# A change to a kernel

A Trainium2 kernel in raw Bass. Each change is traced through the code before it is run; then its result is given, and at the end why.

## The inputs

The reference program's inputs, by name, type and shape:

~~~text
L0_attn_x: float32 [1, 2048, 128]
L0_attn_Wqkv: float32 [128, 384]
L0_attn_bqkv: float32 [384]
L0_attn_Wout: float32 [128, 128]
L0_attn_bout: float32 [128]
L0_ffn_fast_b: float32 [16, 16]
L0_ffn_w_fc: float32 [512, 128]
L0_ffn_w_proj: float32 [128, 512]
L0_ffn_u: float32 [512, 16]
L0_ffn_v: float32 [16, 128]
L0_ffn_gate: float32 []
L1_attn_Wq: float32 [128, 128]
L1_attn_Wk: float32 [128, 128]
L1_attn_Wv: float32 [128, 128]
L1_attn_Wo: float32 [128, 128]
L1_ffn_wq: float32 [128, 128]
L1_ffn_wk: float32 [128, 128]
L1_ffn_wv: float32 [128, 128]
L1_ffn_wo: float32 [128, 128]
L1_ffn_w_router: float32 [128, 8]
L1_ffn_wg: float32 [8, 128, 384]
L1_ffn_wu: float32 [8, 128, 384]
L1_ffn_wd: float32 [8, 384, 128]
L1_ffn_g1: float32 [128]
L1_ffn_g2: float32 [128]
~~~

## The kernel

This version passes the check below. Parts that the changes do not touch are left out, as marked.

~~~python
from contextlib import ExitStack
import numpy as np
import concourse.bass as bass
from concourse import mybir
P = 128
S = 2048
T = S // P
H, D = 16, 8
HQ = 4
NQ = H // HQ
CH = 512
NC = S // CH
TC = CH // P
E = 8
HID = 384
HC = HID // P
F0 = 512
RANK = 16
STACK = 8 * D
KROWS = 96
Q_PARTS = (0, 1, 2, 0, 1, 2, 0, 1)
K_PARTS = (0, 0, 0, 1, 1, 1, 2, 2)
SM_SCALE = float(1.0 / np.sqrt(D))
F32 = mybir.dt.float32
BF16 = mybir.dt.bfloat16
ALU = mybir.AluOpType
ACT = mybir.ActivationFunctionType
AX = mybir.AxisListType
PAIR_OF_ONES = float(np.array([0x3F803F80], np.uint32).view(np.float32)[0])
FLOOR = -3.0e38
MASKED = -1.0e30
GROUPS = [(c, t) for c in range(NC) for t in range(TC * (c + 1))]
NG = len(GROUPS)
DIAG = [k for k, (c, t) in enumerate(GROUPS) if t >= TC * c]
LAST = [max(k for k, (c, t) in enumerate(GROUPS) if c == cc) for cc in range(NC)]
ALONE, PAIRED = 6, 3
RING = 4
def first_pass_order():
    order, late = [], []
    for cq in range(NC):
        for n, (g, i, kc) in enumerate((g, i, kc) for g in range(HQ) for i in range(TC) for kc in range(cq + 1)):
            if n == 4:
                order += late
            order.append(("max", cq, g, i, kc))
        late = [("turn", cq)]
    return order + late
UNITS = first_pass_order()
NU = len(UNITS)
LEAD = 45
RATE = 6
def first_pass_steps():
    steps = [[] for _ in range(NG)]
    for u in range(LEAD, NU - 1):
        steps[(u - LEAD) // RATE].append((0, u))
    k = (NU - 2 - LEAD) // RATE + 1
    steps[k].append((0, NU - 1))
    left = NG - 1 - k
    for u in range(LEAD):
        steps[k + 1 + u * left // LEAD].append((1, u))
    return steps
STEPS = first_pass_steps()
STAGED = 16 * (len(Q_PARTS) + len(K_PARTS) + 1)
assert NG % RING == 0
def first_bank(u, alone):
    return u % (ALONE if alone else PAIRED)
def first_free(u):
    return u + 1 + (1 if u < NU % PAIRED else 0)
class Chain:
    def __init__(self, eng, sem):
        self.eng, self.sem, self.n = eng, sem, 0
    def then(self, ins):
        self.n += 1
        ins.then_inc(self.sem, 1)
        self.eng.wait_ge(self.sem, self.n)
class Core:
    def __init__(self, nc, ctx):
        self.nc, self.ctx = nc, ctx
    def sb(self, name, shape, dt=F32):
        return self.ctx.enter_context(self.nc.sbuf_tensor(name, shape, dt))
    def sem(self, name):
        return self.ctx.enter_context(self.nc.semaphore(name))
    def dram(self, name, shape, dt):
        return self.nc.dram_tensor(name, shape, dt, kind="Internal").ap()
def fresh(eng, value, most):
    if value is None or isinstance(value, int):
        return value
    with eng.register() as reg:
        eng.reg_mov(reg, value)
        return eng.snap(reg, min_val=0, max_val=most)
def wait_apart(eng, sem, value, ticks):
    eng.wait_ge(sem, value)
    eng.sem_inc(ticks, 1)
def load(nc, core, tag, pairs):
    landed = core.sem(f"{tag}_landed")
    with nc.Block() as block:
        @block.sync
        def _(sp):
            for dst, src in pairs[0::2]:
                sp.dma_start(dst, src).then_inc(landed, 16)
            sp.wait_ge(landed, 16 * len(pairs))
        @block.scalar
        def _(act):
            for dst, src in pairs[1::2]:
                act.dma_start(dst, src).then_inc(landed, 16)
def constants(nc, core, c):
    made = core.sem("const_made")
    with nc.Block() as block:
        @block.gpsimd
        def _(pool):
            ch = Chain(pool, made)
            for name, word in (("qs", 0.0), ("ks", PAIR_OF_ONES)):
                ch.then(pool.memset(c[name][STACK:KROWS].rearrange("p a h t -> p (a h t)").bitcast(F32), word))
            ch.then(pool.memset(c["ident"][:], 0.0))
            ch.then(pool.memset(c["identb"][:], 0.0))
            ch.then(pool.memset(c["future"][:], 0.0))
            ch.then(pool.affine_select(out=c["ident"][:], in_=c["ident"][:], compare_op=ALU.not_equal, fill=1.0,
                                       base=0, pattern=[[-1, P]], channel_multiplier=1))
            ch.then(pool.affine_select(out=c["identb"][:], in_=c["identb"][:], compare_op=ALU.not_equal, fill=1.0,
                                       base=0, pattern=[[-1, P]], channel_multiplier=1))
            ch.then(pool.affine_select(out=c["future"][:], in_=c["future"][:], compare_op=ALU.is_ge, fill=MASKED,
                                       base=0, pattern=[[-1, P]], channel_multiplier=1))
def norm_transpose(nc, core, ps, ident, tag, src, tok, cols, rms_gain=None, eps=1e-5):
    st = core.sb(f"{tag}_st", [P, T, 6])
    mv = core.sb(f"{tag}_mv", [P, T, 2])
    var = core.sb(f"{tag}_var", [P, T])
    root = core.sb(f"{tag}_root", [P, T])
    rstd = core.sb(f"{tag}_rstd", [P, T])
    chain = core.sem(f"{tag}_chain")
    var_ready, root_ready = core.sem(f"{tag}_var"), core.sem(f"{tag}_root")
    tok_ready, transposed, moved = core.sem(f"{tag}_tok"), core.sem(f"{tag}_tr"), core.sem(f"{tag}_moved")
    with nc.Block() as block:
        @block.vector
        def _(dve):
            ch = Chain(dve, chain)
            for t in range(T):
                last = dve.bn_stats(st[:, t, :], src[:, t, :])
            ch.then(last)
            for t in range(T):
                last = dve.bn_aggr(mv[:, t, :], st[:, t, :])
            ch.then(last)
            if rms_gain is None:
                dve.tensor_scalar(var[:], mv[:, :, 1], eps, None, ALU.add).then_inc(var_ready, 1)
            else:
                ch.then(dve.tensor_tensor(var[:], mv[:, :, 0], mv[:, :, 0], ALU.mult))
                dve.scalar_tensor_tensor(out=var[:], in0=mv[:, :, 1], scalar=eps, in1=var[:],
                                         op0=ALU.add, op1=ALU.add).then_inc(var_ready, 1)
            dve.wait_ge(root_ready, 1)
            ch.then(dve.reciprocal(rstd[:], root[:]))
            for t in range(T):
                if rms_gain is None:
                    dve.tensor_scalar(tok[:, t, :], src[:, t, :], mv[:, t, 0:1], rstd[:, t:t + 1],
                                      ALU.subtract, ALU.mult).then_inc(tok_ready, 1)
                else:
                    dve.scalar_tensor_tensor(out=tok[:, t, :], in0=src[:, t, :], scalar=rstd[:, t:t + 1],
                                             in1=rms_gain[:], op0=ALU.mult, op1=ALU.mult).then_inc(tok_ready, 1)
        @block.scalar
        def _(act):
            act.wait_ge(var_ready, 1)
            act.activation(root[:], var[:], ACT.Sqrt).then_inc(root_ready, 1)
            for n in range(NC):
                act.wait_ge(transposed, n + 1)
                act.copy(cols[:, n * CH:(n + 1) * CH], ps[:, n, :]).then_inc(moved, 1)
        @block.tensor
        def _(pe):
            for t in range(T):
                pe.wait_ge(tok_ready, t + 1)
                ins = pe.transpose(ps[:, t // TC, (t % TC) * P:(t % TC + 1) * P], tok[:, t, :], ident[:])
                if t % TC == TC - 1:
                    ins.then_inc(transposed, 1)
def split_parts(dve, ch, src, parts, rest):
    ch.then(dve.tensor_copy(parts[:, 0, :], src))
    ch.then(dve.tensor_tensor(rest, src, parts[:, 0, :], ALU.subtract))
    ch.then(dve.tensor_copy(parts[:, 1, :], rest))
    ch.then(dve.tensor_tensor(rest, rest, parts[:, 1, :], ALU.subtract))
    return dve.tensor_copy(parts[:, 2, :], rest)
def project_values(pe, ps, cols, wv, ready, free, v):
    for n in range(NC):
        for i in range(TC):
            t = n * TC + i
            ins = pe.matmul(ps[:, 4 + n, i * P:(i + 1) * P], cols[:, t * P:(t + 1) * P], wv, start=True, stop=True)
        ins.then_inc(ready, 1)
def qkv_plain(nc, core, ps, tag, cols, wqkv, bias, bias_v, values, parts_dram):
    flat = core.sb(f"{tag}_qk", [P, 2, S])
    rest = core.sb(f"{tag}_rest", [P, S])
    parts = core.sb(f"{tag}_parts", [P, 2, 3, S], BF16)
    biask = core.sb(f"{tag}_biask", [P, 1])
    mm, moved, chain = core.sem(f"{tag}_mm"), core.sem(f"{tag}_moved"), core.sem(f"{tag}_chain")
    vmm, kb, split, stored = core.sem(f"{tag}_vmm"), core.sem(f"{tag}_kb"), core.sem(f"{tag}_split"), core.sem(f"{tag}_stored")
    with nc.Block() as block:
        @block.tensor
        def _(pe):
            for x in range(2):
                for n in range(NC):
                    if x:
                        pe.wait_ge(moved, n + 1)
                    pe.matmul(ps[:, n, :], wqkv[:, x * P:(x + 1) * P], cols[:, n * CH:(n + 1) * CH],
                              start=True, stop=True).then_inc(mm, 1)
            project_values(pe, ps, cols, wqkv[:, 2 * P:3 * P], vmm, None, None)
        @block.scalar
        def _(act):
            act.wait_ge(kb, 1)
            for x in range(2):
                for n in range(NC):
                    act.wait_ge(mm, x * NC + n + 1)
                    act.activation(flat[:, x, n * CH:(n + 1) * CH], ps[:, n, :], ACT.Identity,
                                   bias=(biask[:] if x else bias[:, 0:1]),
                                   scale=(SM_SCALE if x else 1.0)).then_inc(moved, 1)
        @block.vector
        def _(dve):
            ch = Chain(dve, chain)
            dve.tensor_scalar(biask[:], bias[:, 1:2], SM_SCALE, None, ALU.mult).then_inc(kb, 1)
            for x in range(2):
                dve.wait_ge(moved, NC * (x + 1))
                split_parts(dve, ch, flat[:, x, :], parts[:, x], rest[:]).then_inc(split, 1)
            for n in range(NC):
                dve.wait_ge(vmm, n + 1)
                dve.tensor_tensor(values[:, n * TC:(n + 1) * TC, :],
                                  ps[:, 4 + n, :].rearrange("p (a b) -> p a b", a=TC),
                                  bias_v[:].rearrange("p (o b) -> p o b", o=1).to_broadcast([P, TC, P]), ALU.add)
        @block.sync
        def _(sp):
            for x in range(2):
                sp.wait_ge(split, x + 1)
                sp.dma_start(parts_dram[x].rearrange("a p t -> p a t"), parts[:, x]).then_inc(stored, 16)
            sp.wait_ge(stored, 32)
def qkv_rope(nc, core, ps, tag, cols, wq, wqr, wk, wkr, wv, cos, sin, values, finish, k_scale, parts_dram=None,
             out=None):
    flat = out if out is not None else core.sb(f"{tag}_qk", [P, 2, S])
    turn = core.sb(f"{tag}_turn", [P, S])
    mm, used, chain = core.sem(f"{tag}_mm"), core.sem(f"{tag}_used"), core.sem(f"{tag}_chain")
    vmm, split, stored = core.sem(f"{tag}_vmm"), core.sem(f"{tag}_split"), core.sem(f"{tag}_stored")
    vmoved = core.sem(f"{tag}_vmoved")
    parts = core.sb(f"{tag}_parts", [P, 2, 3, S], BF16) if parts_dram is not None else None
    with nc.Block() as block:
        @block.tensor
        def _(pe):
            for x, (w, wr) in enumerate(((wq, wqr), (wk, wkr))):
                for n in range(NC):
                    u = x * NC + n
                    if u >= 2:
                        pe.wait_ge(used, 2 * (u - 1))
                    for y, ww in enumerate((w, wr)):
                        ins = pe.matmul(ps[:, 2 * (u % 2) + y, :], ww, cols[:, n * CH:(n + 1) * CH],
                                        start=True, stop=True)
                    ins.then_inc(mm, 1)
            project_values(pe, ps, cols, wv, vmm, None, None)
        @block.vector
        def _(dve):
            ch = Chain(dve, chain)
            for x in range(2):
                s = k_scale if x else 1.0
                for n in range(NC):
                    u = x * NC + n
                    sl = slice(n * CH, (n + 1) * CH)
                    dve.wait_ge(mm, u + 1)
                    dve.scalar_tensor_tensor(out=flat[:, x, sl], in0=ps[:, 2 * (u % 2), :], scalar=s,
                                             in1=cos[:, sl], op0=ALU.mult, op1=ALU.mult).then_inc(used, 1)
                    dve.scalar_tensor_tensor(out=turn[:, sl], in0=ps[:, 2 * (u % 2) + 1, :], scalar=s,
                                             in1=sin[:, sl], op0=ALU.mult, op1=ALU.mult).then_inc(used, 1)
                dve.wait_ge(used, 2 * NC * (x + 1))
                ch.then(dve.tensor_tensor(flat[:, x, :], flat[:, x, :], turn[:], ALU.add))
                if finish == "relu":
                    ch.then(dve.tensor_scalar(flat[:, x, :], flat[:, x, :], 0.0, None, ALU.max))
                else:
                    split_parts(dve, ch, flat[:, x, :], parts[:, x], turn[:]).then_inc(split, 1)
                    dve.wait_ge(split, x + 1)
        @block.scalar
        def _(act):
            for n in range(NC):
                act.wait_ge(vmm, n + 1)
                act.copy(values[:, n * TC:(n + 1) * TC, :],
                         ps[:, 4 + n, :].rearrange("p (a b) -> p a b", a=TC)).then_inc(vmoved, 1)
        if parts_dram is not None:
            @block.sync
            def _(sp):
                for x in range(2):
                    sp.wait_ge(split, x + 1)
                    sp.dma_start(parts_dram[x].rearrange("a p t -> p a t"), parts[:, x]).then_inc(stored, 16)
                sp.wait_ge(stored, 32)
def attention(nc, core, ps, tag, parts_dram, values, c, ctxu, scratch):
    qs, ks = c["qs"], c["ks"]
    probs = core.sb(f"{tag}_probs", [P, RING, HQ, CH])
    vq = core.sb(f"{tag}_vq", [P, T, HQ, 32])
    RC = HQ * TC
    part_max = core.sb(f"{tag}_pmax", [P, NC, RC, NC])
    neg_max = core.sb(f"{tag}_nmax", [P, NC, RC])
    max_parts = core.sb(f"{tag}_mparts", [P, NC, 2, RC], BF16)
    max_rows = core.sb(f"{tag}_mrows", [2 * RC, NC, P], BF16)
    dens = core.sb(f"{tag}_dens", [P, HQ * S // P])
    rdens = core.sb(f"{tag}_rdens", [P, HQ * S // P])
    rrows = core.sb(f"{tag}_rrows", [P, S])
    nothing = core.sb(f"{tag}_nothing", [P, 8])
    qs2 = qs[:].rearrange("p a h t -> p (a h t)")
    ks2 = ks[:].rearrange("p a h t -> p (a h t)")
    ctx2 = ctxu[:].rearrange("p a t -> p (a t)")
    QB = HQ * S
    max_dram, den_dram, rden_dram = scratch
    prepared, ticks, ticks_pool = core.sem(f"{tag}_prepared"), core.sem(f"{tag}_ticks"), core.sem(f"{tag}_ticks_pool")
    with nc.Block() as block:
        @block.vector
        def _(dve):
            dve.memset(part_max[:], FLOOR)
            dve.memset(ctxu[:, 0, :], 1.0)
            dve.memset(vq[:], 0.0).then_inc(prepared, 1)
            dve.wait_ge(prepared, 1)
            dve.memset(vq[:, :, :, D:D + 1], 1.0)
    staged = core.sem(f"{tag}_staged")
    v_placed = core.sem(f"{tag}_v_placed")
    a_scored = core.sem(f"{tag}_a_scored")
    a_free = core.sem(f"{tag}_a_free")
    neg_ready = core.sem(f"{tag}_neg_ready")
    chain = core.sem(f"{tag}_chain")
    rows_ready = core.sem(f"{tag}_rows_ready")
    max_stored = core.sem(f"{tag}_max_stored")
    max_loaded = core.sem(f"{tag}_max_loaded")
    b_scored = core.sem(f"{tag}_b_scored")
    exped = core.sem(f"{tag}_exped")
    masked = core.sem(f"{tag}_masked")
    pv_done = core.sem(f"{tag}_pv_done")
    ctx_moved = core.sem(f"{tag}_ctx_moved")
    den_out, den_in = core.sem(f"{tag}_den_out"), core.sem(f"{tag}_den_in")
    rden_made, rden_out = core.sem(f"{tag}_rden_made"), core.sem(f"{tag}_rden_out")
    rden_in, scaled = core.sem(f"{tag}_rden_in"), core.sem(f"{tag}_scaled")
    B0, O0 = 3, 7
    with nc.Block() as block:
        @block.sync
        def _(sp):
            def stage(j, buf):
                for x, (stack, which) in enumerate(((qs2, Q_PARTS), (ks2, K_PARTS))):
                    for r, part in enumerate(which):
                        sp.dma_start(
                            stack[r * D:(r + 1) * D, bass.ds(buf * QB, QB)].rearrange("d (h t) -> d h t", h=HQ),
                            parts_dram[x, part, bass.ds(j * HQ * D, HQ * D), :].rearrange("(h d) t -> d h t", h=HQ)
                        ).then_inc(staged, 16)
                sp.dma_start(qs2[STACK:STACK + 2, bass.ds(buf * QB, QB)],
                             qs2[STACK + 2:STACK + 4, bass.ds(buf * QB, QB)]).then_inc(staged, 16)
            def maxima(j, buf, cq):
                sp.wait_ge(rows_ready, j * NC + cq + 1)
                sp.dma_start(max_dram[bass.ds(j, 1), cq].rearrange("o r q -> (o r) q"),
                             max_rows[:, cq, :]).then_inc(max_stored, 16)
                sp.wait_ge(max_stored, j * 16 * NC + 16 * (NC + cq + 1))
                sp.dma_start(qs[STACK:STACK + 2, bass.ds(buf, 1), :, cq * CH:(cq + 1) * CH],
                             max_dram[bass.ds(j, 1), cq].rearrange("o (a g i) q -> a o g (i q)", a=2, g=HQ)
                             ).then_inc(max_loaded, 16)
            def normalise(j):
                sp.wait_ge(ctx_moved, j * NC + 1)
                sp.dma_start(den_dram[bass.ds(j, 1)].rearrange("o g t -> (o g) t"),
                             ctx2[D:P:32, bass.ds(j * S, S)]).then_inc(den_out, 16)
                sp.wait_ge(den_out, j * 16 + 16)
                sp.dma_start(dens[:], den_dram[bass.ds(j, 1)].rearrange("o g (a b) -> (o g a) b", b=HQ * S // P)
                             ).then_inc(den_in, 16)
                sp.wait_ge(rden_made, j + 1)
                sp.dma_start(rden_dram[bass.ds(j, 1)].rearrange("o g (a b) -> (o g a) b", b=HQ * S // P),
                             rdens[:]).then_inc(rden_out, 16)
                sp.wait_ge(rden_out, j * 16 + 16)
                sp.wait_ge(scaled, j + 1)
                for g in range(HQ):
                    sp.dma_start(rrows[32 * g:32 * g + 32, :],
                                 rden_dram[bass.ds(j, 1), g, :].to_broadcast([32, S])).then_inc(rden_in, 16)
            def body(j, ahead):
                maxima(j, j % 2, 1)
                if ahead:
                    sp.wait_ge(pv_done, j * NG + RING)
                    stage(j + 1, (j + 1) % 2)
                normalise(j)
                maxima(j, j % 2, 2)
                maxima(j, j % 2, 3)
                if ahead:
                    maxima(j + 1, (j + 1) % 2, 0)
            stage(0, 0)
            maxima(0, 0, 0)
            with sp.Fori(0, NQ - 1) as j:
                body(j, True)
            body(NQ - 1, False)
            normalise(NQ)
        @block.tensor
        def _(pe):
            def first_unit(j, buf, u, alone):
                kind, cq = UNITS[u][:2]
                bank = first_bank(u, alone)
                if alone:
                    if u >= ALONE:
                        pe.wait_ge(a_free, u - ALONE + 1 + PAIRED)
                elif kind == "turn":
                    wait_apart(pe, a_free, j * NU + first_free(u), ticks)
                else:
                    pe.wait_ge(a_free, j * NU + first_free(u))
                if kind == "turn":
                    wait_apart(pe, neg_ready, j * NC + cq + 1, ticks)
                    pe.transpose(ps[0:2 * RC, bank, 0:P // 2].bitcast(BF16),
                                 max_parts[:, cq].rearrange("p a r -> p (a r)"), c["identb"][:]).then_inc(a_scored, 1)
                    return
                _, _, g, i, kc = UNITS[u]
                diagonal = kc == cq
                w = P * (i + 1) if diagonal else CH
                ins = pe.matmul(ps[:, bank, 0:w], qs2[0:KROWS, bass.ds(buf * QB + g * S + cq * CH + i * P, P)],
                                ks2[0:KROWS, bass.ds(buf * QB + g * S + kc * CH, w)], start=True, stop=not diagonal)
                if diagonal:
                    ins = pe.matmul(ps[:, bank, w - P:w], c["identb"][:], c["future"][:], start=False, stop=True)
                ins.then_inc(a_scored, 1)
            def scores(j, buf, k, heads):
                cq, t = GROUPS[k]
                skip = max(0, t - TC * cq) * P
                for g in heads:
                    pe.wait_ge(exped, j * HQ * NG + HQ * k + g + 1)
                    pe.matmul(ps[:, B0 + g, skip:CH], ks2[0:KROWS, bass.ds(buf * QB + g * S + t * P, P)],
                              qs2[0:KROWS, bass.ds(buf * QB + g * S + cq * CH + skip, CH - skip)],
                              start=True, stop=True).then_inc(b_scored, 1)
            def product(j, k):
                cq, t = GROUPS[k]
                skip = max(0, t - TC * cq) * P
                pe.wait_ge(exped, j * HQ * NG + HQ * k + 2 * HQ)
                if k in DIAG:
                    pe.wait_ge(masked, j * len(DIAG) + DIAG.index(k) + 1)
                if t == 0:
                    pe.wait_ge(ctx_moved, j * NC + cq + 1)
                for g in range(HQ):
                    ins = pe.matmul(ps[32 * g:32 * g + 32, O0, skip:CH], vq[:, t, g, :],
                                    probs[:, k % RING, g, skip:CH], start=(t == 0), stop=(k == LAST[cq]),
                                    skip_group_check=True)
                ins.then_inc(pv_done, 1)
            def first_pass_alone():
                pe.wait_ge(staged, STAGED)
                for u in range(LEAD):
                    first_unit(0, 0, u, True)
                pe.wait_ge(a_free, LEAD + PAIRED)
            def both_passes(j, bufb, bufa, ahead):
                pe.wait_ge(v_placed, j + 1)
                entered = False
                for k in range(NG):
                    bufb, bufa = fresh(pe, bufb, 1), fresh(pe, bufa, 1)
                    share = [(n, u) for n, u in STEPS[k] if ahead or not n]
                    def some(n):
                        for on, u in share[:n]:
                            first_unit(j + on, bufa if on else bufb, u, False)
                        del share[:n]
                    if share and share[0][0] and not entered:
                        pe.wait_ge(staged, (j + 2) * STAGED)
                        entered = True
                    if GROUPS[k][1] == 0:
                        pe.wait_ge(max_loaded, j * 16 * NC + 16 * (GROUPS[k][0] + 1))
                    for heads in ((0,), (1,), (2,), (3,)):
                        some(1)
                        scores(j, bufb, k, heads)
                    some(1)
                    if k:
                        product(j, k - 1)
                    some(len(share))
                product(j, NG - 1)
            first_pass_alone()
            with pe.Fori(0, NQ - 1) as j:
                both_passes(j, j % 2, (j + 1) % 2, True)
            both_passes(NQ - 1, (NQ - 1) % 2, None, False)
        @block.scalar
        def _(act):
            def body(j):
                for k, (cq, t) in enumerate(GROUPS):
                    skip = max(0, t - TC * cq) * P
                    act.wait_ge(pv_done, j * NG + k + 1)
                    for g in range(HQ):
                        act.wait_ge(b_scored, j * HQ * NG + HQ * k + g + 1)
                        act.activation(probs[:, k % RING, g, skip:CH], ps[:, B0 + g, skip:CH],
                                       ACT.Exp).then_inc(exped, 1)
            with act.Fori(0, NQ) as j:
                body(j)
        @block.gpsimd
        def _(pool):
            def mask(j, n):
                k = DIAG[n]
                cq, t = GROUPS[k]
                skip = (t - TC * cq) * P
                tri = probs[:, k % RING, :, skip:skip + P]
                wait_apart(pool, exped, j * HQ * NG + HQ * k + 2 * HQ, ticks_pool)
                pool.affine_select(out=tri, in_=tri, compare_op=ALU.is_ge, fill=0.0, base=0,
                                   pattern=[[0, HQ], [1, P]], channel_multiplier=-1).then_inc(masked, 1)
            def scale(j):
                pool.wait_ge(rden_in, j * 64 + 64)
                ctx = ctx2[:, bass.ds(j * S, S)]
                pool.tensor_tensor(ctx, ctx, rrows[:], ALU.mult).then_inc(scaled, 1)
            pool.memset(nothing[:, 0:1], 0.0).then_inc(scaled, 1)
            with pool.Fori(0, NQ) as j:
                for n in range(len(DIAG)):
                    mask(j, n)
                    if n == 3 * TC - 1:
                        scale(j)
            scale(NQ)
        @block.vector
        def _(dve):
            def place_values(j):
                dve.tensor_copy(vq[:, :, :, 0:D],
                                values[:].rearrange("p t (q d) -> p q t d", d=HQ * D)[:, bass.ds(j, 1)]
                                .rearrange("p o t (h d) -> p (o t) h d", h=HQ)).then_inc(v_placed, 1)
            def first_unit(j, alone, u):
                kind, cq = UNITS[u][:2]
                bank = first_bank(u, alone)
                dve.wait_ge(a_scored, j * NU + u + 1)
                if kind == "turn":
                    dve.wait_ge(max_stored, j * 16 * NC + 16 * (cq + 1))
                    dve.tensor_copy(max_rows[:, cq, :], ps[0:2 * RC, bank, 0:P // 2].bitcast(BF16)
                                    ).then_inc(rows_ready, 1)
                    dve.wait_ge(rows_ready, j * NC + cq + 1)
                    dve.memset(nothing[:, 1:2], 0.0).then_inc(a_free, 1)
                    return
                _, _, g, i, kc = UNITS[u]
                w = P * (i + 1) if kc == cq else CH
                dve.tensor_reduce(part_max[:, cq, g * TC + i, kc:kc + 1], ps[:, bank, 0:w], AX.X,
                                  ALU.max).then_inc(a_free, 1)
                if (g, i, kc) == (HQ - 1, TC - 1, cq):
                    dve.wait_ge(a_free, j * NU + u + 1 + PAIRED)
                    dve.tensor_reduce(neg_max[:, cq, :], part_max[:, cq], AX.X, ALU.max, negate=True
                                      ).then_inc(chain, 1)
                    dve.wait_ge(chain, j * 2 * NC + 2 * cq + 1)
                    dve.tensor_copy(max_parts[:, cq, 0, :], neg_max[:, cq, :]).then_inc(chain, 1)
                    dve.wait_ge(chain, j * 2 * NC + 2 * cq + 2)
                    dve.tensor_tensor(max_parts[:, cq, 1, :], neg_max[:, cq, :], max_parts[:, cq, 0, :],
                                      ALU.subtract).then_inc(neg_ready, 1)
            def move_context(j, cq):
                dve.wait_ge(pv_done, j * NG + LAST[cq] + 1 + RING)
                dve.tensor_copy(ctx2[:, bass.ds(j * S + S + cq * CH, CH)], ps[:, O0, :]
                                ).then_inc(ctx_moved, 1)
            def reciprocals(j):
                dve.wait_ge(den_in, j * 16 + 16)
                dve.reciprocal(rdens[:], dens[:]).then_inc(rden_made, 1)
            def body(j, ahead):
                for k in range(NG):
                    for cq in range(NC - 1):
                        if k == LAST[cq] + 2:
                            move_context(j, cq)
                    if k == 3:
                        reciprocals(j)
                    for n, u in STEPS[k]:
                        if ahead or not n:
                            first_unit(j + n, False, u)
                move_context(j, NC - 1)
            dve.memset(nothing[:, 2:3], 0.0).then_inc(a_free, PAIRED)
            dve.memset(nothing[:, 3:4], 0.0).then_inc(exped, HQ)
            dve.memset(nothing[:, 4:5], 0.0).then_inc(pv_done, RING)
            dve.memset(nothing[:, 5:6], 0.0).then_inc(ctx_moved, 1)
            dve.memset(nothing[:, 6:7], 0.0).then_inc(max_stored, 16 * NC)
            place_values(0)
            for u in range(LEAD):
                first_unit(0, True, u)
            with dve.Fori(0, NQ - 1) as j:
                body(j, True)
                place_values(j + 1)
            body(NQ - 1, False)
            reciprocals(NQ)
def project_context(nc, core, ps, tag, ctxu, wo, base, out):
    done, chain = core.sem(f"{tag}_done"), core.sem(f"{tag}_read")
    with nc.Block() as block:
        @block.tensor
        def _(pe):
            for n in range(NC):
                for i in range(TC):
                    t = n * TC + i
                    for q in range(NQ):
                        ins = pe.matmul(ps[:, n, i * P:(i + 1) * P], ctxu[:, 1 + q, t * P:(t + 1) * P], wo[:, q, :],
                                        start=(q == 0), stop=(q == NQ - 1))
                ins.then_inc(done, 1)
        @block.vector
        def _(dve):
            for n in range(NC):
                dve.wait_ge(done, n + 1)
                sl = slice(n * TC, (n + 1) * TC)
                dve.tensor_tensor(out[:, sl, :], ps[:, n, :].rearrange("p (a b) -> p a b", a=TC), base[:, sl, :],
                                  ALU.add).then_inc(chain, 1)
def ffn0_weights(nc, core, ps, ident, w_fc, w_proj, fbT, v, uT, gate, fcT, projT):
    G = F0 // P
    sums = core.sb("f0_sums", [P, G + 1])
    scale = core.sb("f0_scale", [P, G + 1])
    half = core.sb("f0_half", [P, 2, G + 1])
    tern = core.sb("f0_tern", [P, 2, F0])
    low = core.sb("f0_low", [P, 2, F0])
    m1 = core.sb("f0_m1", [RANK, P])
    chain, made, small = core.sem("f0_chain"), core.sem("f0_made"), core.sem("f0_small")
    turned, m1_moved, lowrank = core.sem("f0_turned"), core.sem("f0_m1_moved"), core.sem("f0_lowrank")
    wide = [w_fc[:].rearrange("p a b -> p (a b)"), w_proj[:]]
    with nc.Block() as block:
        @block.vector
        def _(dve):
            ch = Chain(dve, chain)
            ch.then(dve.tensor_reduce(sums[:, 0:G], w_fc[:], AX.X, ALU.add, apply_absolute_value=True))
            ch.then(dve.tensor_reduce(sums[:, G:G + 1], w_proj[:], AX.X, ALU.add, apply_absolute_value=True))
            ch.then(dve.tensor_scalar(scale[:, 0:G], sums[:, 0:G], 1.0 / P, 1e-5, ALU.mult, ALU.max))
            ch.then(dve.tensor_scalar(scale[:, G:], sums[:, G:], 1.0 / F0, 1e-5, ALU.mult, ALU.max))
            ch.then(dve.tensor_scalar(half[:, 0, :], scale[:], 0.5, None, ALU.mult))
            ch.then(dve.tensor_scalar(half[:, 1, :], scale[:], -0.5, None, ALU.mult))
            for x in range(2):
                for g in range(G):
                    s = g if x == 0 else G
                    sl = slice(g * P, (g + 1) * P)
                    w = wide[x][:, sl]
                    ch.then(dve.tensor_scalar(tern[:, x, sl], w, half[:, 0, s:s + 1], None, ALU.is_gt))
                    ch.then(dve.tensor_scalar(low[:, x, sl], w, half[:, 1, s:s + 1], None, ALU.is_lt))
                    ch.then(dve.tensor_tensor(tern[:, x, sl], tern[:, x, sl], low[:, x, sl], ALU.subtract))
                    ch.then(dve.tensor_tensor(tern[:, x, sl], tern[:, x, sl], w, ALU.subtract))
                    ch.then(dve.tensor_tensor(tern[:, x, sl], tern[:, x, sl], w, ALU.add))
                    dve.tensor_scalar(tern[:, x, sl], tern[:, x, sl], scale[:, s:s + 1], None,
                                      ALU.mult).then_inc(made, 1)
            dve.wait_ge(small, 1)
            dve.tensor_copy(m1[:], ps[0:RANK, 2, 0:P]).then_inc(m1_moved, 1)
            dve.wait_ge(turned, 1)
            dve.tensor_copy(projT[:].rearrange("p a b -> p (a b)"), ps[:, 1, :])
            ch.then(dve.tensor_copy(fcT[:], ps[:, 0, :]))
            dve.wait_ge(lowrank, 1)
            ch.then(dve.scalar_tensor_tensor(out=fcT[:], in0=ps[:, 3, :], scalar=gate[:, 0:1], in1=fcT[:],
                                             op0=ALU.mult, op1=ALU.add))
        @block.tensor
        def _(pe):
            pe.matmul(ps[0:RANK, 2, 0:P], fbT[:], v[:], start=True, stop=True).then_inc(small, 1)
            for x in range(2):
                for g in range(G):
                    pe.wait_ge(made, x * G + g + 1)
                    ins = pe.transpose(ps[:, x, g * P:(g + 1) * P], tern[:, x, g * P:(g + 1) * P], ident[:])
            ins.then_inc(turned, 1)
            pe.wait_ge(m1_moved, 1)
            pe.matmul(ps[:, 3, :], m1[:], uT[:], start=True, stop=True).then_inc(lowrank, 1)
def ffn0(nc, core, ps, cols, fcT, projT, acc):
    G = F0 // P
    relu = core.sb("ffn0_relu", [P, 2, G, CH])
    up, relued, squared, down, added = (core.sem(f"ffn0_{n}") for n in ("up", "relued", "squared", "down", "added"))
    with nc.Block() as block:
        @block.tensor
        def _(pe):
            for n in range(NC + 1):
                if n < NC:
                    for g in range(G):
                        if n:
                            pe.wait_ge(relued, (n - 1) * G + g + 1)
                        pe.matmul(ps[:, g, :], fcT[:, g * P:(g + 1) * P], cols[:, n * CH:(n + 1) * CH],
                                  start=True, stop=True).then_inc(up, 1)
                if n:
# ... lines 633 to 642 left out
        def _(act):
            for n in range(NC):
                if n >= 2:
                    act.wait_ge(down, n - 1)
                for g in range(G):
                    act.wait_ge(up, n * G + g + 1)
                    act.activation(relu[:, n % 2, g, :], ps[:, g, :], ACT.Relu).then_inc(relued, 1)
        @block.vector
        def _(dve):
            for n in range(NC + 1):
                if n < NC:
                    dve.wait_ge(relued, (n + 1) * G)
                    dve.tensor_tensor(relu[:, n % 2], relu[:, n % 2], relu[:, n % 2], ALU.mult).then_inc(squared, 1)
                if n:
                    m = n - 1
                    sl = slice(m * TC, (m + 1) * TC)
                    dve.wait_ge(down, n)
                    dve.tensor_tensor(acc[:, sl, :], ps[:, 4 + m % 2, :].rearrange("p (a b) -> p a b", a=TC),
                                      acc[:, sl, :], ALU.add).then_inc(added, 1)
def linear_attention(nc, core, ps, ident, qk, values, wo, blocks, acc):
# ... lines 663 to 672 left out
    with nc.Block() as block:
        @block.tensor
        def _(pe):
# ... lines 676 to 687 left out
            for n in range(NC):
                if n >= 1:
                    pe.wait_ge(normed, n)
                pe.matmul(ps[:, 6, :], kden[:], qk[:, 0, n * CH:(n + 1) * CH], start=True, stop=True)
                pe.matmul(ps[:, 7, :], vk[:], qk[:, 0, n * CH:(n + 1) * CH], start=True, stop=True).then_inc(applied, 1)
            for n in range(NC):
                pe.wait_ge(normed, n + 1)
# ... lines 695 to 699 left out
        def _(act):
            for n in range(NC):
                act.wait_ge(turned, n + 1)
                act.copy(ktok[:, n * TC:(n + 1) * TC, :],
                         ps[:, n, :].rearrange("p (a b) -> p a b", a=TC)).then_inc(moved, 1)
        @block.vector
        def _(dve):
# ... lines 707 to 712 left out
            for n in range(NC):
                sl = slice(n * CH, (n + 1) * CH)
                dve.wait_ge(applied, n + 1)
                ch.then(dve.tensor_scalar(den[:, sl], ps[:, 6, :], 1e-6, None, ALU.add))
# ... lines 717 to 723 left out
def route(nc, core, ps, cols, w_router, order, combine):
    shape = [P, T, E]
    logits, left, pick, first, second, ex = (core.sb(f"rt_{n}", shape) for n in
                                             ("logits", "left", "pick", "first", "second", "ex"))
    best = core.sb("rt_best", [P, T])
    rank = core.sb("rt_rank", [P, T])
# ... lines 730 to 732 left out
    def wide(x):
        return x[:].rearrange("p (t o) -> p t o", o=1).to_broadcast(shape)
    with nc.Block() as block:
        @block.tensor
        def _(pe):
            for t in range(T):
                ins = pe.matmul(ps[:, 0, t * E:(t + 1) * E], cols[:, t * P:(t + 1) * P], w_router[:], start=True, stop=True)
            ins.then_inc(scored, 1)
        @block.vector
        def _(dve):
            ch = Chain(dve, chain)
            def one_hot(values, top, out):
                ch.then(dve.tensor_reduce(top[:], values[:], AX.X, ALU.max))
                ch.then(dve.tensor_tensor(pick[:], values[:], wide(top), ALU.is_equal))
                ch.then(dve.tensor_tensor(pick[:], pick[:], order[:], ALU.mult))
                ch.then(dve.tensor_reduce(rank[:], pick[:], AX.X, ALU.max))
                ch.then(dve.tensor_tensor(out[:], order[:], wide(rank), ALU.is_equal))
            dve.wait_ge(scored, 1)
            ch.then(dve.tensor_copy(logits[:], ps[:, 0, 0:T * E].rearrange("p (t e) -> p t e", e=E)))
            one_hot(logits, best, first)
            ch.then(dve.scalar_tensor_tensor(out=left[:], in0=first[:], scalar=FLOOR, in1=logits[:],
                                             op0=ALU.mult, op1=ALU.add))
            one_hot(left, best2, second)
            dve.tensor_tensor(ex[:], logits[:], wide(best), ALU.subtract).then_inc(shifted, 1)
            ch.then(dve.tensor_tensor(first[:], first[:], second[:], ALU.add))
# ... lines 758 to 763 left out
        def _(act):
            act.wait_ge(shifted, 1)
            act.activation(ex[:], ex[:], ACT.Exp).then_inc(exped, 1)
def experts(nc, core, ps, cols, wg, wu, wd, combine, acc):
    silu = core.sb("moe_silu", [P, 2, CH])
    act_ = core.sb("moe_act", [P, 2, HC, CH])
    names = ("gu", "silued", "mixed", "down", "added")
    gu, silued, mixed, down, added = (core.sem(f"moe_{n}") for n in names)
    W_UNIT = NC * HC
# ... lines 773 to 777 left out
    with nc.Block() as block:
        def weights(b):
            return wcur[:, b, 0:HID], wcur[:, b, HID:2 * HID], wcur[:, b, 2 * HID:]
        @block.tensor
        def _(pe):
            def expert(e, half):
                wgn, wun, _ = weights(half)
                pe.wait_ge(w_placed[half], e * 24 + 48)
                for n in range(NC):
                    for h in range(HC):
                        u = half * W_UNIT + n * HC + h
                        b = 2 * (u % 2)
                        pe.wait_ge(mixed, e * W_UNIT + u + 1)
                        pe.matmul(ps[:, b, :], wgn[:, h * P:(h + 1) * P], cols[:, n * CH:(n + 1) * CH],
                                  start=True, stop=True)
                        pe.matmul(ps[:, b + 1, :], wun[:, h * P:(h + 1) * P], cols[:, n * CH:(n + 1) * CH],
                                  start=True, stop=True).then_inc(gu, 1)
                    if n:
                        down_product(e, half, n - 1)
                down_product(e, half, NC - 1)
            def down_product(e, half, n):
                d = half * NC + n
                pe.wait_ge(mixed, e * W_UNIT + (d + 1) * HC + 2)
                pe.wait_ge(added, e * NC + d + 1)
                _, _, wdn = weights(half)
                for i in range(TC):
                    for h in range(HC):
                        ins = pe.matmul(ps[:, 4 + n % 2, i * P:(i + 1) * P], act_[:, n % 2, h, i * P:(i + 1) * P],
                                        wdn[:, h * P:(h + 1) * P], start=(h == 0), stop=(h == HC - 1))
                ins.then_inc(down, 1)
# ... lines 808 to 812 left out
        def _(sp):
            with sp.Fori(0, E // 2) as pair:
                e = pair * 2
                for half in range(2):
                    sp.wait_ge(down, e * NC + NC * (half + 1))
                    wgn, wun, wdn = weights(half)
                    one = bass.ds(e + half, 1)
                    sp.dma_start(wgn, wg[one].rearrange("o d h -> (o d) h")).then_inc(w_placed[half], 16)
                    sp.dma_start(wun, wu[one].rearrange("o d h -> (o d) h")).then_inc(w_placed[half], 16)
                    sp.dma_start(wdn.rearrange("p (c d) -> p c d", c=HC),
                                 wd[one].rearrange("o (c p) d -> p (o c) d", p=P)).then_inc(w_placed[half], 16)
        @block.scalar
        def _(act):
            with act.Fori(0, E // 2) as pair:
                e = pair * 2
                for u in range(2 * W_UNIT):
                    act.wait_ge(gu, e * W_UNIT + u + 1)
                    act.wait_ge(mixed, e * W_UNIT + u + 1)
                    act.activation(silu[:, u % 2, :], ps[:, 2 * (u % 2), :], ACT.Silu).then_inc(silued, 1)
        @block.vector
        def _(dve):
            def add(e, half, n):
                d = half * NC + n
                dve.wait_ge(down, e * NC + d + 1 + 2 * NC)
                for i in range(TC):
                    t = n * TC + i
                    ins = dve.scalar_tensor_tensor(out=acc[:, t, :], in0=ps[:, 4 + n % 2, i * P:(i + 1) * P],
                                                   scalar=combine2[:, bass.ds(e * T + half * T + t, 1)],
                                                   in1=acc[:, t, :], op0=ALU.mult, op1=ALU.add)
                ins.then_inc(added, 1)
# ... lines 843 to 862 left out
def build(nc, a, out):
    with ExitStack() as outer:
        core = Core(nc, outer)
        ps = outer.enter_context(nc.psum_tensor("psum", [P, 8, CH], F32))
# ... lines 867 to 877 left out
        def tokens(ap):
            return ap.rearrange("(t p) d -> p t d", p=P)
        def quad_rows(wo, dst):
            return [(dst[32 * g:32 * g + D, :, :], wo.rearrange("(q g d) n -> g d q n", q=NQ, g=HQ)[g])
                    for g in range(HQ)]
        def zero(tag, tensors):
            z = core.sem(f"{tag}_zero")
            with nc.Block() as block:
                @block.vector
                def _(dve):
                    for t in tensors:
                        dve.memset(t[:], 0.0).then_inc(z, 1)
# ... lines 890 to 915 left out
                    def _(dve):
                        for t in range(T):
                            dve.tensor_tensor(x[:, t, :], x[:, t, :], bout[:], ALU.add).then_inc(b, 1)
# ... lines 919 to 965 left out
                def _(dve):
                    dve.tensor_tensor(x[:], x[:], hid[:], ALU.add).then_inc(s, 1)
# ... lines 968 to 972 left out
                def _(sp):
                    sp.dma_start(tokens(out), x[:]).then_inc(stored, 16)
                    sp.wait_ge(stored, 16)
def shape_tables():
    t = np.arange(S, dtype=np.float32)
    f = (1.0 / 10000.0 ** (np.arange(0, D, 2, dtype=np.float32) / D)).astype(np.float32)
    ang = np.einsum("i,j->ij", t, f)
    cos, sin = np.cos(ang).T, np.sin(ang).T
    head = np.arange(P) % D
    sign_pairs = np.where(head % 2, 1.0, -1.0)[:, None].astype(np.float32)
    sign_halves = np.where(head >= D // 2, 1.0, -1.0)[:, None].astype(np.float32)
    return {"cos_pairs": cos[head // 2], "sin_pairs": sin[head // 2] * sign_pairs,
            "cos_halves": cos[head % (D // 2)], "sin_halves": sin[head % (D // 2)] * sign_halves,
            "blocks": (np.arange(P)[:, None] // D == np.arange(P)[None] // D).astype(np.float32),
            "order": np.tile(E - np.arange(E, dtype=np.float32), (T, 1))}
def kernel(**inputs):
# ... lines 989 to 1008 left out
    for name, arr in arrays.items():
        arr = np.ascontiguousarray(arr)
        feed[f"in_{name}"] = arr
        aps[name] = nc.dram_tensor(f"in_{name}", arr.shape, mybir.dt.from_np(arr.dtype), kind="ExternalInput").ap()
    out = nc.dram_tensor("out", (S, P), F32, kind="ExternalOutput").ap()
    build(nc, aps, out)
    r = _run(nc, [feed], core_ids=[0])
    return r.results[0]["out"].reshape(1, S, P)
~~~

## The check

Each version is built for the chip and then run in the instruction-level simulator with its race detector on. The run must end, and the outputs must be finite and agree with the reference within bounds. A version can fail by a data race, a semaphore race, a deadlock, NaN or inf, wrong values, a read of memory that it has not written, or a refusal by the build. The simulator fills memory that was never written with NaN and refuses most reads of bytes that still belong to an earlier tile.

## Change 1, to the kernel above

~~~diff
--- before.py
+++ after.py
@@ -46,17 +46,37 @@
     return order + late
 UNITS = first_pass_order()
 NU = len(UNITS)
-LEAD = 45
-RATE = 6
+LEAD = 60
+RATIO = 5.6
+READ = 58
+def unit_columns(u):
+    if UNITS[u][0] == "turn":
+        return P + READ
+    _, cq, _, i, kc = UNITS[u]
+    return (P * (i + 1) if kc == cq else CH) + READ
+def group_columns(k):
+    cq, t = GROUPS[k]
+    return CH - max(0, t - TC * cq) * P
 def first_pass_steps():
-    steps = [[] for _ in range(NG)]
+    steps, owed, k = [[] for _ in range(NG)], 0.0, 0
     for u in range(LEAD, NU - 1):
-        steps[(u - LEAD) // RATE].append((0, u))
-    k = (NU - 2 - LEAD) // RATE + 1
+        while owed >= RATIO * group_columns(k):
+            owed -= RATIO * group_columns(k)
+            k += 1
+        steps[k].append((0, u))
+        owed += unit_columns(u)
+    k += 1
     steps[k].append((0, NU - 1))
-    left = NG - 1 - k
+    k += 1
+    total = sum(unit_columns(u) for u in range(LEAD))
+    left = sum(group_columns(n) for n in range(k, NG - 1))
+    done, passed = 0.0, group_columns(k)
     for u in range(LEAD):
-        steps[k + 1 + u * left // LEAD].append((1, u))
+        while done > total * passed / left and k < NG - 2:
+            k += 1
+            passed += group_columns(k)
+        steps[k].append((1, u))
+        done += unit_columns(u)
     return steps
 STEPS = first_pass_steps()
 STAGED = 16 * (len(Q_PARTS) + len(K_PARTS) + 1)
~~~

### Trace

1. The hunk, piece by piece.
 - `LEAD` goes from 45 to 60: more first-pass units run in `first_pass_alone` and in the look-ahead `(1, u)` entries. This touches banks 0-5 when alone and 0-2 when paired, plus `a_scored`, `a_free`, `neg_ready`, `rows_ready`, `max_stored` and, through `maxima`, `max_loaded`.
 - `RATE` is replaced by `RATIO = 5.6` and `READ = 58`, with the pure Python helpers `unit_columns` and `group_columns`.
 - `first_pass_steps` deals units out by column cost. It alters only which group `k` holds each unit. No tile, shape or operand is new.

2. Unit numbers. Chunk cq gives 16(cq+1) max units, and a turn is inserted after four units of the next chunk. So cq0 is 0-15, turn0 is 20, cq1 ends at 48, cq2 starts at 49, turn1 is 53, cq2 ends at 97, turn2 is 102, cq3 ends at 162, turn3 is 163, and NU = 164. NG = 40, chunk starts are k = 0, 4, 12, 24, and `LAST` = 3, 11, 23, 39. With LEAD 45 only turn0 was in the lead. With LEAD 60 turn0 and turn1 both are.

3. New steps for the `(0, u)` part. Each group's budget is 5.6 times its columns: 2867 for 512, 2150 for 384, 1434 for 256, 717 for 128. Cumulative: k0 2867, k3 7168, k7 18637, k8 21504, k11 25805, k20 51610, k21 53760. Units 60-101 cost 1140 + 3*6072 + 1896 = 21252, so turn2 falls at k = 8. Units through 162 total 52950, and unit 162 starts from 52380, so it is at k = 21. Turn3 is at k = 22. Is each turn before the group that needs its maxima? Turn2 at 8 precedes 12 and turn3 at 22 precedes 24, so no cycle arises there.

4. The `(1, u)` part begins at k = 23. The lead costs 6048 + 15168 + 186 + 1896 + 186 + 3036 = 26520. `left` over k = 23..38 is 128 + 6144 + 512 + 384 + 256 = 7424. Turn0 has 7688 done before it, needing 2152 passed columns: k = 27. Turn1 has 23298 done, needing 6522: k = 36. The guard `k < NG - 2` keeps every index at 38 or below. All 60 lead units are emitted once, in order.

5. Banks. Can a bank be rewritten early? Alone, unit 59 waits `a_free >= 59 - 6 + 1 + 3 = 57`, which is 54 units freed (0-53), and unit 53 held bank 5. Turn1 uses bank 53 % 6 = 5 after unit 47 is freed. Then `pe.wait_ge(a_free, LEAD + PAIRED)` = 63 empties all six before scores use bank 3. Paired unit 60 takes bank 0 with wait 61. Since NU % 3 = 2, unit 0 of the next quarter waits for unit 162, also bank 0. The banks close.

6. Does the DVE stall in a cycle? `move_context` for cq0 comes at k = 5 and waits `pv_done` for product(3). PE issues that at k = 4, behind at most five units of STEPS[4], which the DVE serves before it reaches k = 5. The same holds at 13 and 25. `reciprocals` at k = 3 needs `den_in`; SP gets there after `maxima(j, .., 1)`, whose `rows_ready` is now met earlier. The pool's `scale(j)` depends on the same chain. No deadlock is found.

7. Turn1 in the lead and `max_rows[:, 1, :]`. The DVE waits `max_stored >= j*64 + 32`. For j = 0 the initial 64 meets it. For quarter j+1 it needs the cq1 store of quarter j, which SP waited for long before. `max_parts[:, 1]` was read by the former turn1, whose `a_scored` the DVE has consumed. These accesses are ordered.

8. Are the two rows in `qs` written too early? `maxima(.., 1)` loads partitions 64-65 of chunk 1. The first-pass readers of that chunk are units 16-48 less turn0, and `rows_ready` for turn1 follows them. Chunk 2 units 54-59 read other columns. The write is safe against earlier readers.

9. Now `max_loaded`. SP issues the load with `.then_inc(max_loaded, 16)` and never waits on it. PE waits `max_loaded >= j*64 + 16*(cq + 1)` only where `GROUPS[k][1] == 0`. What kept load cq+1 from being in flight during the wait for load cq? Before the change the turn did. Turn1 was at (53-45)//6 = 1, after PE's wait at k = 0. Turn2 was at 9, after the wait at 4. Turn3 was at 20, after 12. The next turn0 was at 21 + 20*19//45 = 29, after 24. Each next load depended on `rows_ready`, hence on a transpose that PE issued after passing the previous wait.

10. After the change: turn2 at 8 follows 4, turn3 at 22 follows 12, and turn0 at 27 follows 24. But turn1 sits in `first_pass_alone` for quarter 0 and at k = 36 of quarter j for quarter j+1, both before PE's k = 0 wait for load 0. SP runs `maxima(0, 0, 0)`, then `maxima(j, j % 2, 1)`: wait `rows_ready >= 2`, store, wait `max_stored`, load 1. Nothing there waits for load 0. PE then waits `max_loaded >= 16` while load 0 and load 1 can both be adding to it.

11. Is that wait exact? The Trainium skill's page "DMA: Bandwidth & Descriptors" states that two DMAs in flight on one semaphore can meet a wait meant for the first, and that a two-engine HWDGE transfer adds 14 at once. The destination here has two partitions outermost, so 14 + 14 = 28 passes 16 with no data landed.

12. Does the intervening store close it? That page also says an increment lands after earlier writes from the same SDMA engine. The 32-row store spans 16 engines, which would cover the two used by load 0, so silicon may well be safe. The page still says completion is not FIFO per issuing engine and names the full semaphore count as the author's ordering. The code has no wait on load 0 before load 1, so a checker following semaphores sees either load meeting PE's wait. Elsewhere the code takes care: `den_out` and `max_stored` are waited for by SP, and `rden_in` is gated by `scaled`.

13. Consequence: `scores` at k = 0 reads partitions 64-65 of `qs` in chunk 0 under that ambiguous wait. The missing order is in the semaphore itself, so it would be named before the data access it guards.

14. Weighing. The schedule tables, banks and deadlock paths hold. The one broken property is the separation of consecutive `max_loaded` increments from PE's waits, lost in quarter 0 and in every later quarter. The forecast is a semaphore race on `max_loaded`. A pass stays possible if the detector credits the store's completion, or the queue's order, to load 0.

Verdict before the run: it fails with a semaphore race (chance of passing: 24 in 100).

### Result

The version failed with a semaphore race.

~~~text
SemaphoreRace: PE (I-19021) waits for semaphore $139 a0_max_loaded >= 16, which can be met by SP (I-745) (incremented it to 16) and also by SP (I-780) (incremented it to 32): on hardware the wait may pass after either.
~~~

## Trying a fix

Step 10 found it: load 0 is SP's I-745 to 16, load 1 is SP's I-780 to 32, and PE's I-19021 waits for `a0_max_loaded >= 16`. SP must wait for each load inside `maxima`, which covers every quarter and chunk.

~~~diff
--- before.py
+++ after.py
@@ -363,4 +363,5 @@
                              max_dram[bass.ds(j, 1), cq].rearrange("o (a g i) q -> a o g (i q)", a=2, g=HQ)
                              ).then_inc(max_loaded, 16)
+                sp.wait_ge(max_loaded, j * 16 * NC + 16 * (cq + 1))
             def normalise(j):
                 sp.wait_ge(ctx_moved, j * NC + 1)
~~~

Every later `max_loaded` increment is now ordered after the increments that PE's wait counts, so it cannot meet that wait in their place. The counts match PE's: quarter j, chunk cq gives `j * 64 + 16 * (cq + 1)`. SP waits only for its own issued transfer, so no cycle through PE or DVE is added. What remains is a second fault in the new schedule that this one hid; banks, `max_stored` and `neg_ready` recount cleanly, so a pass is likely. Chance of passing: 87 in 100.

The patched version passed the check.

The run confirms that the added `sp.wait_ge` closes the race and that no second fault shows in the check; nothing was run on a chip. It cures the fault and keeps the change whole. It gives up the overlap of each load with SP's next work. Only the wait after load 0 was needed: the later loads already depend on turns that PE issues behind its previous wait.

## Why change 1 failed

For a wait for at least a count, an uncounted increment is safe if it is ordered after the wait or after the counted increments; the message applies this rule. Before, turn1 behind PE's k = 0 wait gave the first order.

On a chip (not run), SP waits for the 16-engine cq1 store before load 1. By the DMA skill page's write ordering, load 0's data is likely in place.

The trace in hindsight. The forecast was right. Step 10 decided it, resting on the old placements in step 9; the recounted units, costs and steps (8, 22, 27, 36, and formerly 1, 9, 20, 29) hold.

Step 11 is false where it says "14 + 14 = 28 passes 16 with no data landed". Load 1 is issued only after the full `max_stored` count for the cq1 store, whose 32 rows use 16 engines, so its 14 come after load 0's writes by the skill page's ordering. Step 12 largely corrects this.

The result settles step 14's doubt: the detector does not take the store's completion as proof of load 0's increment of `max_loaded`. The patched version passes once SP waits for load 0 itself. Neither run settles the behaviour on a chip.

To carry over. When a schedule change moves a producer ahead of a consumer's wait, check for each counting semaphore shared by DMAs that the next increment still depends on the consumer having passed the previous wait, or on the increments which that wait counts having arrived; otherwise the checker reports that either increment can meet it.
